# Buffering of the transposed row-shift tile in the attention phase's software pipeline

A Trainium2 kernel in Tile, reviewed for correctness before it was run.

## The reference

~~~python
import numpy as np
import jax
import jax.numpy as jnp
def _softmax(x, axis=-1):
    return jax.nn.softmax(x, axis=axis)
def _gelu(x):
    return jax.nn.gelu(x, approximate=True)
def _silu(x):
    return jax.nn.silu(x)
def _sigmoid(x):
    return jax.nn.sigmoid(x)
def _layernorm(x, axis=-1, eps=1e-05):
    m = jnp.mean(x, axis=axis, keepdims=True)
    v = jnp.var(x, axis=axis, keepdims=True)
    return (x - m) / jnp.sqrt(v + eps)
def _scatter_add(tgt, idx, src, axis=0):
    return tgt.at[idx].add(src)
def _segment_sum(src, seg, n):
    return jax.ops.segment_sum(src, seg, n)
kernel_name = 'mk_sandwich_d1_jaxref_r4_4a7449'
def setup_inputs(seed: int=0):
    np.random.seed(seed)
    _w = jnp.asarray
    def _L0_attn_setup():
        import jax, jax.numpy as jnp
        import numpy as np
        import math
        HIDDEN = 512
        NUM_HEADS = 16
        HEAD_SIZE = HIDDEN // NUM_HEADS
        BATCH = 2
        SEQ = 512
        key = jax.random.key(seed)
        k_x, k_wq, k_bq, k_wo, k_bo = jax.random.split(key, 5)
        scale_in = 1.0 / math.sqrt(HIDDEN)
        return {'x': jax.random.normal(k_x, (BATCH, SEQ, HIDDEN), dtype=jnp.float32), 'Wqkv': jax.random.normal(k_wq, (HIDDEN, 3 * HIDDEN), dtype=jnp.float32) * scale_in, 'bqkv': jax.random.normal(k_bq, (3 * HIDDEN,), dtype=jnp.float32) * 0.01, 'Wo': jax.random.normal(k_wo, (HIDDEN, HIDDEN), dtype=jnp.float32) * scale_in, 'bo': jax.random.normal(k_bo, (HIDDEN,), dtype=jnp.float32) * 0.01}
    _L0_attn_in = _L0_attn_setup()
    def _L0_ffn_setup():
        import jax, jax.numpy as jnp
        import numpy as np
        ZERO_POINT = 128.0
        def _dequant(wq, scale):
            return (wq.astype(jnp.float32) - ZERO_POINT) * scale[:, None]
        key = jax.random.key(seed)
        ks = jax.random.split(key, 7)
        H, I = (512, 2048)
        B, S = (2, 512)
        hidden_state = jax.random.normal(ks[0], (B, S, H), dtype=jnp.float32)
        gate_w = jax.random.randint(ks[1], (I, H), 0, 64, dtype=jnp.int32)
        up_w = jax.random.randint(ks[2], (I, H), 0, 64, dtype=jnp.int32)
        down_w = jax.random.randint(ks[3], (H, I), 0, 64, dtype=jnp.int32)
        gate_scale = jax.random.uniform(ks[4], (I,), dtype=jnp.float32) * 0.02
        up_scale = jax.random.uniform(ks[5], (I,), dtype=jnp.float32) * 0.02
        down_scale = jax.random.uniform(ks[6], (H,), dtype=jnp.float32) * 0.02
        return {'hidden_state': hidden_state, 'gate_w': gate_w, 'gate_scale': gate_scale, 'up_w': up_w, 'up_scale': up_scale, 'down_w': down_w, 'down_scale': down_scale}
    _L0_ffn_in = _L0_ffn_setup()
    _d = {'L0_attn_x': _L0_attn_in['x'], 'L0_attn_Wqkv': _L0_attn_in['Wqkv'], 'L0_attn_bqkv': _L0_attn_in['bqkv'], 'L0_attn_Wo': _L0_attn_in['Wo'], 'L0_attn_bo': _L0_attn_in['bo'], 'L0_ffn_gate_w': _L0_ffn_in['gate_w'], 'L0_ffn_gate_scale': _L0_ffn_in['gate_scale'], 'L0_ffn_up_w': _L0_ffn_in['up_w'], 'L0_ffn_up_scale': _L0_ffn_in['up_scale'], 'L0_ffn_down_w': _L0_ffn_in['down_w'], 'L0_ffn_down_scale': _L0_ffn_in['down_scale']}
    _x0 = _d['L0_attn_x']
    _d['L0_attn_x'] = jax.random.normal(jax.random.fold_in(jax.random.key(seed), 1), (4, 1024, 512), dtype=_x0.dtype)
    del _x0
    return _d
def reference(L0_attn_x, L0_attn_Wqkv, L0_attn_bqkv, L0_attn_Wo, L0_attn_bo, L0_ffn_gate_w, L0_ffn_gate_scale, L0_ffn_up_w, L0_ffn_up_scale, L0_ffn_down_w, L0_ffn_down_scale):
    def _L0_attn_ref(x, Wqkv, bqkv, Wo, bo):
        import jax, jax.numpy as jnp
        import numpy as np
        import math
        HIDDEN = 512
        NUM_HEADS = 16
        HEAD_SIZE = HIDDEN // NUM_HEADS
        BATCH = 2
        SEQ = 512
        b, s, _ = x.shape
        kqv = x @ Wqkv + bqkv
        kqv = kqv.reshape(b, s, 3, NUM_HEADS, HEAD_SIZE)
        q = kqv[:, :, 0]
        k = kqv[:, :, 1]
        v = kqv[:, :, 2]
        scores = jnp.einsum('bsnh,btnh->bnst', k, q) / math.sqrt(HEAD_SIZE)
        ones = jnp.ones_like(scores)
        scores = jnp.triu(scores) + -10000.0 * jnp.tril(ones, k=-1)
        attn = jax.nn.softmax(scores, axis=2)
        out = jnp.einsum('bnkq,bknh->bqnh', attn, v)
        out = out.reshape(b, s, NUM_HEADS * HEAD_SIZE)
        return out @ Wo + bo
    def _L0_ffn_ref(hidden_state, gate_w, gate_scale, up_w, up_scale, down_w, down_scale):
        import jax, jax.numpy as jnp
        import numpy as np
        ZERO_POINT = 128.0
        def _dequant(wq, scale):
            return (wq.astype(jnp.float32) - ZERO_POINT) * scale[:, None]
        Wg = _dequant(gate_w, gate_scale)
        Wu = _dequant(up_w, up_scale)
        Wd = _dequant(down_w, down_scale)
        g = jnp.einsum('bsh,ih->bsi', hidden_state, Wg)
        u = jnp.einsum('bsh,ih->bsi', hidden_state, Wu)
        h = jax.nn.silu(g) * u
        return jnp.einsum('bsi,hi->bsh', h, Wd)
    x = L0_attn_x
    x = x + _layernorm(_L0_attn_ref(_layernorm(x, axis=-1), L0_attn_Wqkv, L0_attn_bqkv, L0_attn_Wo, L0_attn_bo), axis=-1)
    x = x + _layernorm(_L0_ffn_ref(_layernorm(x, axis=-1), L0_ffn_gate_w, L0_ffn_gate_scale, L0_ffn_up_w, L0_ffn_up_scale, L0_ffn_down_w, L0_ffn_down_scale), axis=-1)
    return x
_drawn_inputs = setup_inputs
def setup_inputs(seed=0):
    import zlib
    import numpy as np
    out = dict(_drawn_inputs(seed))
    spreads = {}
    factors = {}
    for name, (base, spread) in spreads.items():
        noise = np.random.default_rng([zlib.crc32(name.encode()), seed]).standard_normal(out[name].shape)
        drawn = base * np.exp(spread * noise) if base else spread * noise
        out[name] = jnp.asarray(drawn.astype(out[name].dtype))
    for name, factor in factors.items():
        out[name] = (out[name] * factor).astype(out[name].dtype)
    return out
~~~

## The kernel before

This version passed the check below.

~~~python
import math
from contextlib import ExitStack
import concourse.bass as bass
import concourse.tile as tile
from concourse import mybir
from concourse.bass import ts
from concourse.masks import make_identity
from concourse._compat import with_exitstack
F32 = mybir.dt.float32
F32R = mybir.dt.float32r
BF16 = mybir.dt.bfloat16
I32 = mybir.dt.int32
AF = mybir.ActivationFunctionType
ALU = mybir.AluOpType
AX = mybir.AxisListType
P = 128
MASKED = -10000.0
ZERO_POINT = 128.0
EPS = 1e-5
EXACT = 4096.0 - ZERO_POINT
@with_exitstack
def tile_attn_ffn_sandwich(
    ctx: ExitStack,
    tc: tile.TileContext,
    x: bass.AP,
    wqkv: bass.AP,
    bqkv: bass.AP,
    wo: bass.AP,
    bo: bass.AP,
    gate_wt: bass.AP,
    gate_s: bass.AP,
    up_wt: bass.AP,
    up_s: bass.AP,
    down_wt: bass.AP,
    down_s: bass.AP,
    out: bass.AP,
):
    nc = tc.nc
    B, S, H = x.shape
    I = gate_wt.shape[1]
    HC = H // P
    D = 32
    HPB = P // D
    NJ = S // P
    NT = B * NJ
    IC = I // P
    GT = 4
    RSQ = 1.0 / math.sqrt(D)
    IB = 256
    pre = {}
    keep = ctx.enter_context(tc.tile_pool(name="keep", bufs=1))
    dram = ctx.enter_context(
        tc.tile_pool(name="between", bufs=1, space=bass.MemoryType.DRAM)
    )
    x2 = dram.tile([B, S, H], F32, tag="x2", name="x2")
    ident = keep.tile([P, P], F32, tag="ident", name="ident")
    make_identity(nc, ident)
    minus_half = keep.tile([P, 1], F32, tag="minus_half", name="minus_half")
    nc.gpsimd.memset(minus_half, -0.5)
    def mean_rstd(pool, tiles, name):
        n = len(tiles)
        mv = pool.tile([P, n, 2], F32, tag="mv", name=f"mv_{name}")
        for i, t in enumerate(tiles):
            st = pool.tile([P, 6], F32, tag="st", name=f"st_{name}_{i}")
            nc.vector.bn_stats(st, t)
            nc.vector.bn_aggr(mv[:, i, :], st)
        rs = pool.tile([P, n], F32, tag="rs", name=f"rs_{name}")
        nc.gpsimd.tensor_scalar_add(rs, mv[:, :, 1], EPS)
        nc.gpsimd.tensor_tensor(
            mv[:, :, 1], rs, minus_half.to_broadcast((P, n)), ALU.pow
        )
        return mv
    def normalized(dst, src, mv, i):
        nc.vector.tensor_scalar(
            dst, src, mv[:, i, 0:1], mv[:, i, 1:2], ALU.subtract, ALU.mult
        )
    with ExitStack() as actx:
        pctx = actx.enter_context(ExitStack())
        wproj = pctx.enter_context(tc.tile_pool(name="a_proj", bufs=1))
        pxn = pctx.enter_context(tc.tile_pool(name="a_xn", bufs=2))
        def right(name, bufs):
            return actx.enter_context(tc.tile_pool(name=name, bufs=bufs, side="right"))
        e1, e2, e3, p4 = right("a_e1", 1), right("a_e2", 2), right("a_e3", 3), right("a_4", 4)
        cpool = right("a_w", 1)
        p1, p2, p3 = right("a_1", 1), right("a_2", 2), right("a_3", 3)
        ppt = right("a_pt", 5)
        ps_st = actx.enter_context(
            tc.tile_pool(name="a_st", bufs=1, space=bass.MemoryType.PSUM)
        )
        ps_big = actx.enter_context(
            tc.tile_pool(name="a_big", bufs=2, space=bass.MemoryType.PSUM)
        )
        ps_acc = actx.enter_context(
            tc.tile_pool(name="a_acc", bufs=1, space=bass.MemoryType.PSUM)
        )
        wsrc = wqkv.rearrange("(c p) n -> p c n", p=P)
        w_in = {}
        def load_w(hb, parts):
            for which in parts:
                t = wproj.tile([P, HC, P], F32, tag=f"w{which}{hb}", name=f"w{which}{hb}")
                o = which * H + hb * P
                nc.scalar.dma_start(t, wsrc[:, :, o : o + P])
                w_in[which, hb] = t
        wo_sb = cpool.tile([P, HC, H], F32, tag="wo", name="wo_sb")
        b_sb = cpool.tile([P, 3 * HC], F32, tag="b_in", name="b_sb")
        bo_sb = e1.tile([P, H], F32, tag="bo", name="bo_sb")
        nc.scalar.dma_start(b_sb, bqkv)
        load_w(0, range(2))
        rest = [lambda: load_w(0, [2])]
        for hb in range(1, HC):
            rest += [lambda hb=hb, k=k: load_w(hb, [k]) for k in range(3)]
        rest += [
            lambda: nc.scalar.dma_start(wo_sb, wo.rearrange("(c p) n -> p c n", p=P)),
            lambda: nc.scalar.dma_start(bo_sb, bo.to_broadcast((P, H))),
        ]
        bq_sb = cpool.tile([P, HC], F32, tag="bq", name="bq_sb")
        nc.vector.tensor_scalar_mul(bq_sb, b_sb[:, :HC], RSQ)
        ident_bf = cpool.tile([P, P], BF16, tag="ident_bf", name="ident_bf")
        nc.vector.tensor_copy(ident_bf, ident)
        bound = cpool.tile([P, P], F32, tag="bound", name="bound")
        nc.gpsimd.memset(bound, 3.0e38)
        nc.gpsimd.affine_select(
            out=bound, in_=bound, compare_op=ALU.is_ge, fill=MASKED, base=0,
            pattern=[[-1, P]], channel_multiplier=1,
        )
        zero = cpool.tile([P, 1], F32, tag="zero", name="zero")
        nc.gpsimd.memset(zero, 0.0)
        masked = cpool.tile([P, 1], F32, tag="masked", name="masked")
        nc.gpsimd.memset(masked, MASKED)
        ones = cpool.tile([P, D], F32, tag="ones", name="ones")
        nc.gpsimd.memset(ones, 1.0)
        ones_bf = cpool.tile([P, P], BF16, tag="ones_bf", name="ones_bf")
        nc.gpsimd.memset(ones_bf, 1.0)
        sel = cpool.tile([P, P], BF16, tag="sel", name="sel")
        nc.gpsimd.memset(sel, 0.0)
        for h in range(HPB):
            nc.gpsimd.memset(sel[h * D : h * D + 3, h * D : (h + 1) * D], 1.0)
        behind = e1.tile([P, S], F32, tag="behind", name="behind")
        nc.gpsimd.iota(
            behind, pattern=[[-1, S]], base=S - 1, channel_multiplier=0,
            allow_small_or_imprecise_dtypes=True,
        )
        least = [
            cpool.tile([P, 4, HPB], F32, tag=f"least{g}", name=f"least{g}")
            for g in range(S // 512)
        ]
        for g, t in enumerate(least):
            nc.gpsimd.memset(t, -MASKED)
        nc.gpsimd.affine_select(
            out=least[-1], in_=least[-1], compare_op=ALU.is_gt, fill=3.0e38,
            base=4 * P - 1, pattern=[[-P, 4], [0, HPB]], channel_multiplier=-1,
        )
        wide = [
            cpool.tile([P, 4, HPB, D], BF16, tag=f"wide{k}", name=f"wide{k}")
            for k in range(2)
        ]
        for t in wide:
            nc.gpsimd.memset(t, 0.0)
        blocks = [
            src[r * P : (r + 1) * P, k * 512 : (k + 1) * 512]
            for src in (gate_wt, up_wt, down_wt)
            for r in range(src.shape[0] // P)
            for k in range(src.shape[1] // 512)
        ]
        fits = keep.tile([1, 1], I32, tag="fits", name="fits")
        greatest = keep.tile([P, len(blocks)], F32, tag="greatest", name="greatest")
        actx.enter_context(
            tc.manual_schedule(
                engines={
                    mybir.EngineType.PE, mybir.EngineType.Activation,
                    mybir.EngineType.DVE, mybir.EngineType.Pool, mybir.EngineType.SP,
                }
            )
        )
        G = S // 512
        steps = [(b, hb, g) for b in range(B) for hb in range(HC) for g in range(G)]
        at = {}
        n_periods = 0
        for step in steps:
            at[step] = n_periods
            n_periods += 4 * (step[2] + 1)
        LEAD = 12
        state = {}
        later = []
        def by_columns(out, pairs):
            for c, (lhsT, rhs) in enumerate(pairs):
                for k in range(P // D):
                    nc.tensor.matmul(
                        out[k * D : (k + 1) * D, :],
                        lhsT=lhsT[:, k * D : (k + 1) * D],
                        rhs=rhs,
                        start=(c == 0),
                        stop=(c == len(pairs) - 1),
                    )
        def maxima(step, jj, k, halves, alone=False):
            b, hb, g = step
            if ("nm", step) not in state:
                state["nm", step] = e3.tile(
                    [P, 2, 4, HPB], F32, tag="nm", name=f"nm_{b}_{hb}_{g}"
                )
            nm = state["nm", step]
            qT, kT = state["q", b, hb], state["k", b, hb]
            j = 4 * g + jj
            n = min((j + 1) * P - 512 * k, 512)
            for u in halves:
                pool, tag = (ps_st, "st") if alone and u else (ps_big, "big")
                sc = pool.tile(
                    [P, 2, 512], F32, tag=tag,
                    name=f"sc_{b}_{hb}_{j}_{k}_{u}",
                )
                for h in (2 * u, 2 * u + 1):
                    nc.tensor.matmul(
                        sc[:, h % 2, :n],
                        lhsT=qT[h * D : (h + 1) * D, ts(j, P)],
                        rhs=kT[h * D : (h + 1) * D, 512 * k : 512 * k + n],
                        start=True,
                        stop=True,
                    )
                if k == g:
                    nc.vector.tensor_tensor(
                        sc[:, :, n - P : n], sc[:, :, n - P : n],
                        bound.unsqueeze(1).to_broadcast((P, 2, P)), ALU.min,
                    )
                nc.vector.tensor_reduce(
                    nm[:, k, jj, 2 * u : 2 * u + 2], sc[:, :, :n], AX.X, ALU.max, negate=True
                )
        def shift_parts(step):
            g = step[2]
            nm = state["nm", step]
            m = nm[:, 0]
            if g:
                nc.vector.tensor_tensor(m, m, nm[:, 1], ALU.min)
            nc.vector.tensor_tensor(m, m, least[g], ALU.min)
            w = wide[g % 2]
            nc.vector.tensor_copy(w[:, :, :, 0], m)
            nc.vector.tensor_tensor(m, m, w[:, :, :, 0], ALU.subtract)
            nc.vector.tensor_copy(w[:, :, :, 1], m)
            nc.vector.tensor_tensor(w[:, :, :, 2], m, w[:, :, :, 1], ALU.subtract)
        def shift_rows(step):
            b, hb, g = step
            w = wide[g % 2]
            pm = ps_big.tile([P, 4, P], BF16, tag="big", name=f"pm_{b}_{hb}_{g}")
            for jj in range(4):
                nc.tensor.transpose(
                    pm[:, jj, :], w[:, jj].rearrange("p h d -> p (h d)"), ident_bf
                )
            mT = p3.tile([P, 512], BF16, tag="mT", name=f"mT_{b}_{hb}_{g}")
            nc.scalar.copy(mT, pm.rearrange("p j n -> p (j n)"))
            state["mT", step] = mT
        def masked_part(step):
            b, hb, g = step
            mT, vl = state["mT", step], state["vl", b, hb]
            pb = ps_big.tile([P, 512], F32, tag="big", name=f"pb_{b}_{hb}_{g}")
            nc.tensor.matmul(pb, lhsT=sel, rhs=mT, start=True, stop=True)
            t1 = e2.tile([P, 512], F32, tag="t1", name=f"t1_{b}_{hb}_{g}")
            nc.scalar.activation(t1, pb, AF.Exp, bias=masked)
            t2 = e2.tile([P, 512], F32, tag="t2", name=f"t2_{b}_{hb}_{g}")
            def counts():
                if g == G - 1:
                    nc.gpsimd.memset(t1[:, 511:512], 0.0)
                nc.gpsimd.tensor_tensor(t2, behind[:, ts(g, 512)], t1, ALU.mult)
            def sums():
                nc.gpsimd.tensor_tensor(t1, t1, vl[:, 512 * g + 1 : 512 * g + 513], ALU.mult)
            later.extend((counts, sums))
            state["extra", step] = t1, t2
        def weights(step, c, halves):
            b, hb, g = step
            qT, kT, mT = state["q", b, hb], state["k", b, hb], state["mT", step]
            q0 = max(c * P, 512 * g)
            n = 512 * (g + 1) - q0
            st = {}
            for u in halves:
                pool, tag = (ps_big, "big") if u and len(halves) > 1 else (ps_st, "st")
                st[u] = pool.tile([P, 2, 512], F32, tag=tag, name=f"st_{b}_{hb}_{g}_{c}_{u}")
            heads = [h for u in halves for h in (2 * u, 2 * u + 1)]
            for h in heads:
                nc.tensor.matmul(
                    st[h // 2][:, h % 2, :n],
                    lhsT=ones_bf[h * D : h * D + 3, :],
                    rhs=mT[h * D : h * D + 3, 512 - n :],
                    start=True,
                    stop=False,
                )
            for h in heads:
                nc.tensor.matmul(
                    st[h // 2][:, h % 2, :n],
                    lhsT=kT[h * D : (h + 1) * D, ts(c, P)],
                    rhs=qT[h * D : (h + 1) * D, q0 : q0 + n],
                    start=False,
                    stop=True,
                )
            for u in halves:
                pT = ppt.tile([P, 2, 512], F32, tag="pT", name=f"pT_{b}_{hb}_{g}_{c}_{u}")
                nc.scalar.activation(pT[:, :, :n], st[u][:, :, :n], AF.Exp)
                if c >= 4 * g:
                    nc.gpsimd.affine_select(
                        out=pT[:, :, :P], in_=pT[:, :, :P], compare_op=ALU.is_ge, fill=0.0,
                        base=0, pattern=[[0, 2], [1, P]], channel_multiplier=-1,
                    )
                state["pT", step, c, u] = pT
        def values(step, c):
            b, hb, g = step
            v = state["vt", b, hb]
            n = 512 * (g + 1) - max(c * P, 512 * g)
            first, last = c == 0, c == 4 * g + 3
            if first:
                for t in ("po", "pd"):
                    state[t] = ps_acc.tile([P, 512], F32, tag=t, name=f"{t}_{b}_{hb}_{g}")
            pT = [state.pop(("pT", step, c, u)) for u in range(2)]
            for t in ("po", "pd"):
                for h in range(HPB):
                    nc.tensor.matmul(
                        state[t][h * D : (h + 1) * D, 512 - n :],
                        lhsT=v[:, c, h * D : (h + 1) * D] if t == "po" else ones,
                        rhs=pT[h // 2][:, h % 2, :n],
                        start=first,
                        stop=last,
                    )
        def finish(step):
            b, hb, g = step
            if g == 0:
                state["o", b, hb] = p2.tile(
                    [P, S], F32, tag=f"o{hb}", name=f"o_{b}_{hb}"
                )
            o = state["o", b, hb]
            t1, t2 = state.pop(("extra", step))
            nc.vector.tensor_tensor(t2, state["pd"], t2, ALU.add)
            nc.vector.tensor_tensor(t1, state["po"], t1, ALU.add)
            def divide(k):
                nc.vector.reciprocal(t2[:, ts(k, P)], t2[:, ts(k, P)])
                nc.gpsimd.tensor_tensor(
                    o[:, ts(4 * g + k, P)], t1[:, ts(k, P)], t2[:, ts(k, P)], ALU.mult
                )
            for k in range(4):
                later.append(lambda k=k: divide(k))
        def ln_load(b, j):
            xr = e3.tile([P, H], F32, tag="xr", name=f"xr_{b}_{j}")
            nc.sync.dma_start(xr, x[b, j * P : (j + 1) * P, :])
            state["xr", b, j] = xr
        def ln_stats(b, j):
            state["mv", b, j] = mean_rstd(p4, [state["xr", b, j]], f"a{b}_{j}")
        def ln_norm(b, j):
            xn = e2.tile([P, H], F32, tag="xn", name=f"xn_{b}_{j}")
            normalized(xn, state.pop(("xr", b, j)), state.pop(("mv", b, j)), 0)
            state["xn", b, j] = xn
        def ln_turn(b, j):
            if j == 0:
                state["xnT", b] = pxn.tile([P, HC, S], F32, tag="xnT", name=f"xnT_{b}")
            xn = state.pop(("xn", b, j))
            pt = ps_big.tile([P, HC, P], F32, tag="big", name=f"xt_{b}_{j}")
            for c in range(HC):
                nc.tensor.transpose(pt[:, c, :], xn[:, ts(c, P)], ident)
            nc.scalar.copy(state["xnT", b][:, :, ts(j, P)], pt)
        def project(b, hb, which, q):
            xnT = state["xnT", b]
            name = "qkv"[which], b, hb
            if name not in state:
                state[name] = (p3 if which < 2 else p1).tile(
                    [P, S], F32, tag=f"in{which}", name=f"in_{b}_{hb}_{which}"
                )
            pq = ps_big.tile([P, 256], F32, tag="big", name=f"pq_{b}_{hb}_{which}_{q}")
            by_columns(pq, [(w_in[which, hb][:, c, :], xnT[:, c, ts(q, 256)]) for c in range(HC)])
            t = state[name][:, ts(q, 256)]
            if which == 0:
                nc.scalar.activation(t, pq, AF.Identity, bias=bq_sb[:, hb : hb + 1], scale=RSQ)
            else:
                bias = b_sb[:, which * HC + hb : which * HC + hb + 1]
                nc.scalar.activation(t, pq, AF.Identity, bias=bias)
        def turn_v(b, hb, half):
            if half == 0:
                state["vt", b, hb] = p2.tile([P, NJ, P], F32, tag="vt", name=f"vt_{b}_{hb}")
            vT = state["v", b, hb]
            pv = ps_big.tile([P, 4, P], F32, tag="big", name=f"pv_{b}_{hb}_{half}")
            for i in range(4):
                nc.tensor.transpose(pv[:, i, :], vT[:, ts(4 * half + i, P)], ident)
            nc.vector.tensor_copy(state["vt", b, hb][:, 4 * half : 4 * half + 4, :], pv)
        def later_v(b, hb):
            vl = e2.tile([P, S + 1], F32, tag="vl", name=f"vl_{b}_{hb}")
            state["vl", b, hb] = vl
            nc.gpsimd.memset(vl[:, S : S + 1], 0.0)
            nc.vector.tensor_tensor_scan(
                vl[:, S - 1 :: -1], state.pop(("v", b, hb))[:, ::-1],
                zero.to_broadcast((P, S)), 0.0, ALU.add, ALU.add,
            )
        def project_out(b, j, half):
            if half == 0:
                xo = e2.tile([P, H], F32, tag="xo", name=f"xo_{b}_{j}")
                nc.sync.dma_start(xo, x[b, j * P : (j + 1) * P, :])
                state["y"] = e2.tile([P, H], F32, tag="y", name=f"y_{b}_{j}"), xo
            y, xo = state["y"]
            py = ps_big.tile([P, 256], F32, tag="big", name=f"py_{b}_{j}_{half}")
            by_columns(
                py, [(state["o", b, c][:, ts(j, P)], wo_sb[:, c, ts(half, 256)]) for c in range(HC)]
            )
            nc.vector.tensor_tensor(y[:, ts(half, 256)], py, bo_sb[:, ts(half, 256)], ALU.add)
            if half == 1:
                state["ymv", b, j] = mean_rstd(p4, [y], f"o{b}_{j}"), y, xo
        def store_out(b, j):
            mv, y, xo = state.pop(("ymv", b, j))
            normalized(y, y, mv, 0)
            nc.gpsimd.tensor_tensor(xo, xo, y, ALU.add)
            nc.sync.dma_start(x2[b, j * P : (j + 1) * P, :], xo)
        def look_load(n):
            if n < len(blocks):
                state["look", n] = e2.tile([P, 512], I32, tag="look", name=f"look_{n}")
                nc.sync.dma_start(state["look", n], blocks[n])
        def look(n):
            nc.vector.tensor_reduce(
                greatest[:, n : n + 1], state.pop(("look", n)), AX.X, ALU.max,
                apply_absolute_value=True,
            )
            look_load(n + 1)
        def ffn_begin():
            pctx.close()
            pool = ctx.enter_context(tc.tile_pool(name="pre", bufs=1))
            tiles = {
                "gs": [P, IC], "us": [P, IC], "ds": [P, H], "rows": [P, GT, H],
                "hi": [P, HC, GT * P], "lo": [P, HC, GT * P],
                "g": [P, HC, IB], "u": [P, HC, IB], "d": [P, IB // P, H],
            }
            for k, shape in tiles.items():
                dtype = F32 if k in ("gs", "us", "ds", "rows") else F32R
                pre[k] = pool.tile(shape, dtype, tag=f"pre_{k}", name=f"pre_{k}")
            raw = actx.enter_context(tc.tile_pool(name="a_raw", bufs=1))
            for i in range(GT):
                nc.sync.dma_start(pre["rows"][:, i, :], x2[0, i * P : (i + 1) * P, :])
            for k, src in (
                ("g", gate_wt.rearrange("(c p) i -> p c i", p=P)[:, :, :IB]),
                ("u", up_wt.rearrange("(c p) i -> p c i", p=P)[:, :, :IB]),
                ("d", down_wt.rearrange("(k p) h -> p k h", p=P)[:, : IB // P, :]),
            ):
                state["raw", k] = raw.tile(tiles[k], I32, tag=f"raw_{k}", name=f"raw_{k}")
                nc.sync.dma_start(state["raw", k], src)
            nc.sync.dma_start(pre["gs"], gate_s)
            nc.sync.dma_start(pre["us"], up_s)
            nc.sync.dma_start(pre["ds"], down_s.to_broadcast((P, H)))
        def ffn_stage(i):
            if i < GT:
                row = pre["rows"][:, i, :]
                xn = e2.tile([P, H], F32, tag="xn", name=f"xn2_{i}")
                normalized(xn, row, mean_rstd(p4, [row], f"f{i}"), 0)
                state["xn2", i] = xn
            if i > 0:
                xn = state.pop(("xn2", i - 1))
                pt = ps_big.tile([P, HC, P], F32, tag="big", name=f"xt2_{i - 1}")
                for c in range(HC):
                    nc.tensor.transpose(pt[:, c, :], xn[:, ts(c, P)], ident)
                hi, lo = (pre[k][:, :, ts(i - 1, P)] for k in ("hi", "lo"))
                nc.scalar.copy(hi, pt)
                nc.vector.tensor_tensor(lo, pt, hi, ALU.subtract)
            if i < 3:
                k = "gud"[i]
                nc.vector.tensor_scalar_add(pre[k], state.pop(("raw", k)), -ZERO_POINT)
        def check_weights():
            pf = ps_big.tile([P, P], F32, tag="big", name="pf")
            most = p4.tile([P, 1], F32, tag="most", name="most")
            nc.vector.tensor_reduce(most, greatest, AX.X, ALU.max)
            nc.tensor.transpose(pf[:1, :], most, ident)
            top = p4.tile([1, 1], F32, tag="top", name="top")
            nc.vector.tensor_reduce(top, pf[:1, :], AX.X, ALU.max)
            nc.vector.tensor_scalar(fits, top, EXACT, None, ALU.is_le)
        FULL = 1.75
        lanes = {k: [] for k in ("qk", "v", "out")}
        whole = {k: [] for k in ("rows", "ln", "turn")}
        emitted = {}
        def put(lane, cost, due, ready, f, *args):
            lane.append((cost, due, ready, f, args))
        def count(what):
            emitted[what] = emitted.get(what, 0) + 1
        def in_piece(b, hb, which, q):
            project(b, hb, which, q)
            count(("v" if which == 2 else "qk", b, hb))
        def ln_stage(b, j):
            if j < NJ:
                ln_load(b, j)
            if 0 <= j - 1 < NJ:
                ln_stats(b, j - 1)
            if 0 <= j - 2 < NJ:
                ln_norm(b, j - 2)
            if 0 <= j - 3 < NJ:
                ln_turn(b, j - 3)
            count(("ln", b))
        def turn_piece(b, hb, half):
            turn_v(b, hb, half)
            if half:
                later_v(b, hb)
        def out_piece(b, j, half):
            if half == 0 and ("ymv", b, j - 1) in state:
                store_out(b, j - 1)
            project_out(b, j, half)
        NQ = S // 256
        for b in range(B):
            here, after = at[b, 0, 0], at[b, 0, 0] + n_periods // B
            for j in range(NJ + 3):
                put(whole["ln"], 0, here - 24, lambda p, t=here - 46: p >= t, ln_stage, b, j)
            for hb in range(HC):
                i = at[b, hb, 0]
                for q in range(NQ):
                    for which in range(2):
                        put(lanes["qk"], FULL, i - LEAD - 1,
                            lambda p, b=b, i=i: p >= i - 24 and emitted.get(("ln", b)) == NJ + 3,
                            in_piece, b, hb, which, q)
                early = 2 if (b, hb) == (B - 1, HC - 1) else 0
                for q in range(NQ):
                    put(lanes["v"], FULL, i - 4 - 2 * early,
                        lambda p, b=b, i=i - early:
                            p >= i - 11 and emitted.get(("ln", b)) == NJ + 3,
                        in_piece, b, hb, 2, q)
                for half in range(2):
                    put(whole["turn"], 0, i - 2,
                        lambda p, b=b, hb=hb, n=NQ // 2 * (half + 1):
                            emitted.get(("v", b, hb), 0) >= n,
                        turn_piece, b, hb, half)
            for j in range(NJ):
                for half in range(2):
                    due = after + (36 if b == B - 2 else 15)
                    put(lanes["out"], FULL, min(due, n_periods - 1 if j < 4 else n_periods + 9),
                        lambda p, t=after - 5 if j < 4 else after + 3: p >= t,
                        out_piece, b, j, half)
            put(lanes["out"], 0.1, due, lambda p: True, store_out, b, NJ - 1)
        def heads(of, p):
            return sorted(
                (lane[0][1], k) for k, lane in of.items() if lane and lane[0][2](p)
            )
        def piece(lane):
            cost, due, ready, f, args = lane.pop(0)
            f(*args)
            return cost
        spare = [0.0]
        def rate(p):
            may = sorted(w[:2][::-1] for lane in lanes.values() for w in lane if w[2](p))
            got = total = 0.0
            for due, cost in may:
                total += cost
                got = max(got, total / max(due + 1 - p, 1))
            return got
        def fill(p, most):
            while most > 0:
                ahead = heads(lanes, p)
                if not ahead:
                    spare[0] = min(spare[0], FULL)
                    return
                due, k = ahead[0]
                if spare[0] < lanes[k][0][0] / 2 and due > p:
                    return
                spare[0] -= piece(lanes[k])
                most -= 1
        def fill_whole(p):
            ahead = heads(whole, p)
            if ahead:
                piece(whole[ahead[0][1]])
            return bool(ahead)
        while emitted.get(("ln", 0)) != NJ + 3:
            piece(whole["ln"])
            if emitted["ln", 0] >= NJ:
                rest.pop(0)()
            turned = emitted["ln", 0] - 3
            if turned > 0 and turned % 2 == 0:
                for _ in range(2):
                    piece(lanes["qk"])
        assert emitted["qk", 0, 0] == 2 * NQ
        units = []
        for step in steps:
            g = step[2]
            units += [(step, jj, 0) for jj in range(4) if g]
            units += [(step, jj, g) for jj in (3, 2, 1, 0)]
        tiles = [(step, c) for step in steps for c in range(4 * (step[2] + 1))]
        looks = iter(range(len(blocks)))
        look_load(0)
        for p in range(-LEAD, n_periods + 1):
            unit = units[p + LEAD] if p + LEAD < len(units) else None
            now = tiles[p] if 0 <= p < n_periods else None
            before = tiles[p - 1] if p >= 1 else None
            spare[0] = max(spare[0], -FULL / 2) + rate(p)
            if rest:
                rest.pop(0)()
            for u in range(2):
                if now and (unit or u == 0):
                    weights(*now, [u] if unit else range(2))
                if unit and now:
                    maxima(*unit, [1 - u])
                elif unit and u == 0:
                    maxima(*unit, range(2), alone=True)
                if later:
                    later.pop(0)()
                if u == 0:
                    if before:
                        values(*before)
                        if before[1] == 4 * before[0][2] + 3:
                            finish(before[0])
                    if not fill_whole(p) and (not now or now[1] - 4 * now[0][2] > 1):
                        fill(p, 1)
            if unit and unit[1:] == (0, unit[0][2]):
                shift_parts(unit[0])
                put(whole["rows"], 0, p, lambda q, p=p: q > p, shift_rows, unit[0])
            if now and now[1] == 1:
                put(whole["rows"], 0, p + 1, lambda q, p=p: q > p, masked_part, now[0])
            fill(p, 9)
            if p >= 0 and p % 4 != 3:
                n = next(looks, None)
                if n is not None:
                    look(n)
            if p > at[B - 1, HC - 1, 0] - LEAD and not pre and not (lanes["qk"] or lanes["v"]):
                ffn_begin()
                for i in range(GT + 1):
                    put(whole["ln"], 0, n_periods, lambda q, t=p + 3 + i: q >= t, ffn_stage, i)
                put(whole["ln"], 0, n_periods, lambda q: True, check_weights)
        for k in ("rows", "ln", "turn"):
            assert not whole[k], (k, len(whole[k]))
        while later:
            later.pop(0)()
        assert next(looks, None) is None and pre
        while lanes["out"]:
            piece(lanes["out"])
        assert not any(lanes.values()), lanes
    def ffn(exact):
        MM = F32R if exact else F32
        with ExitStack() as fctx:
            fctx.enter_context(
                tc.manual_schedule(
                    engines={
                        mybir.EngineType.PE, mybir.EngineType.Activation,
                        mybir.EngineType.DVE, mybir.EngineType.Pool,
                    }
                )
            )
            def pool(name, bufs, **kw):
                return fctx.enter_context(
                    tc.tile_pool(name=name, bufs=bufs, reuse_waits="tile", **kw)
                )
            wpool = pool("f_w", 1)
            p1 = pool("f_1", 1)
            p3 = pool("f_3", 3)
            p2 = pool("f_2", 2)
            p4 = pool("f_4", 4)
            spool = pool("f_stage", 3)
            e1 = pool("f_e", 1)
            ps_acc = pool("f_acc", 1, space=bass.MemoryType.PSUM)
            ps_gu = pool("f_gu", 4, space=bass.MemoryType.PSUM)
            gs_sb, us_sb, ds_sb = pre["gs"], pre["us"], pre["ds"]
            gw, uw, dw = [], [], []
            gsrc = gate_wt.rearrange("(c p) i -> p c i", p=P)
            usrc = up_wt.rearrange("(c p) i -> p c i", p=P)
            dsrc = down_wt.rearrange("(k p) h -> p k h", p=P)
            def load_blocks(k):
                for blocks, what, src, shape in (
                    (gw, "g", gsrc[:, :, ts(k, IB)], [P, HC, IB]),
                    (uw, "u", usrc[:, :, ts(k, IB)], [P, HC, IB]),
                    (dw, "d", dsrc[:, ts(k, IB // P), :], [P, IB // P, H]),
                ):
                    raw = spool.tile(shape, I32, tag="raw", name=f"raw_{what}{k}")
                    nc.sync.dma_start(raw, src)
                    w = wpool.tile(shape, MM, tag=f"{what}{k}", name=f"{what}{k}")
                    nc.vector.tensor_scalar_add(w, raw, -ZERO_POINT)
                    blocks.append(w)
            rows, means, xns, normed = {}, {}, {}, {}
            def load_rows(t0):
                b, j = divmod(t0, NJ)
                t = p2.tile([P, GT, H], F32, tag="x2", name=f"x2_{t0}")
                rows[t0] = [t[:, i, :] for i in range(GT)]
                for i, row in enumerate(rows[t0]):
                    nc.sync.dma_start(row, x2[b, (j + i) * P : (j + i + 1) * P, :])
            def layernorm_means(t0, tiles):
                mv = mean_rstd(p4, [rows[t0][i] for i in tiles], f"f{t0 + tiles[0]}")
                for k, i in enumerate(tiles):
                    means[t0 + i] = mv, k
            def layernorm_tile(t0, i):
                if i == 0:
                    if exact and t0 // GT % 2 == 0:
                        normed[t0] = [pre["hi"], pre["lo"]]
                    else:
                        normed[t0] = [
                            (p1 if exact else p2).tile(
                                [P, HC, GT * P], MM, tag=f"xnT2{k}", name=f"xnT2{k}_{t0}"
                            )
                            for k in range(1 + exact)
                        ]
                xn = p2.tile([P, H], F32, tag="xn2", name=f"xn2_{t0 + i}")
                normalized(xn, rows[t0][i], *means[t0 + i])
                xns[t0 + i] = xn
            def layernorm_turn(t0, i):
                xn = xns.pop(t0 + i)
                pt = ps_gu.tile([P, HC, P], F32, tag="gu", name=f"xt2_{t0 + i}")
                for c in range(HC):
                    nc.tensor.transpose(pt[:, c, :], xn[:, ts(c, P)], ident)
                parts = [t[:, :, ts(i, P)] for t in normed[t0]]
                nc.scalar.copy(parts[0], pt)
                if exact:
                    nc.vector.tensor_tensor(parts[1], pt, parts[0], ALU.subtract)
            def gate_up(t0, i):
                pg = ps_gu.tile([P, 512], F32, tag="gu", name=f"pg_{t0}_{i}")
                pu = ps_gu.tile([P, 512], F32, tag="gu", name=f"pu_{t0}_{i}")
                xnT = normed[t0]
                for dst, w in ((pg, gw), (pu, uw)):
                    for c in range(HC):
                        for k, part in enumerate(xnT):
                            nc.tensor.matmul(
                                dst,
                                lhsT=w[i * P // IB][:, c, ts(i % (IB // P), P)],
                                rhs=part[:, c, :],
                                start=(c == 0 and k == 0),
                                stop=(c == HC - 1 and k == len(xnT) - 1),
                            )
                s = p2.tile([P, 512], F32, tag="s", name=f"s_{t0}_{i}")
                nc.scalar.activation(s, pg, AF.Silu, scale=gs_sb[:, i : i + 1])
                h = (p2 if exact else p3).tile([P, 512], F32, tag="h", name=f"h_{t0}_{i}")
                nc.vector.scalar_tensor_tensor(
                    h, pu, us_sb[:, i : i + 1], s, ALU.mult, ALU.mult
                )
                if not exact:
                    return [h]
                parts = [
                    p3.tile([P, 512], F32R, tag=f"h{k}", name=f"h{k}_{t0}_{i}")
                    for k in range(2)
                ]
                nc.scalar.copy(parts[0], h)
                nc.vector.tensor_tensor(parts[1], h, parts[0], ALU.subtract)
                return parts
            acc = {}
            def down(t0, i, h, tiles=range(GT)):
                if i == 0:
                    acc[t0] = [
                        ps_acc.tile([P, H], F32, tag=f"acc{t}", name=f"acc_{t0}_{t}")
                        for t in range(GT)
                    ]
                for t in tiles:
                    for k, part in enumerate(h):
                        nc.tensor.matmul(
                            acc[t0][t],
                            lhsT=part[:, ts(t, P)],
                            rhs=dw[i * P // IB][:, i % (IB // P), :],
                            start=(i == 0 and k == 0),
                            stop=(i == IC - 1 and k == len(h) - 1),
                        )
            def empty(t0, i):
                if i == 0:
                    out_y[t0] = e1.tile([P, GT, H], F32, tag="y2", name=f"y2_{t0}"), {}
                nc.vector.tensor_tensor(out_y[t0][0][:, i, :], acc[t0][i], ds_sb, ALU.mult)
            def measure(t0, i):
                y, mv = out_y[t0]
                mv[i] = mean_rstd(p4, [y[:, i, :]], f"y{t0 + i}")
            def store(t0, i, last=False):
                y, mv = out_y[t0]
                b, j = divmod(t0 + i, NJ)
                normalized(y[:, i, :], y[:, i, :], mv[i], 0)
                add = nc.vector if last else nc.gpsimd
                add.tensor_tensor(y[:, i, :], y[:, i, :], rows[t0][i], ALU.add)
                nc.sync.dma_start(out[b, j * P : (j + 1) * P, :], y[:, i, :])
            out_y = {}
            if exact:
                for blocks, k in (gw, "g"), (uw, "u"), (dw, "d"):
                    blocks.append(pre[k])
                rows[0] = [pre["rows"][:, i, :] for i in range(GT)]
                normed[0] = [pre["hi"], pre["lo"]]
            else:
                load_rows(0)
                layernorm_means(0, range(GT))
                for i in range(GT):
                    layernorm_tile(0, i)
                    layernorm_turn(0, i)
                load_blocks(0)
            kept = []
            for t0 in range(0, NT, GT):
                for i in range(IC):
                    kept.append((t0, i, gate_up(t0, i)))
                    if t0 == 0 and i % 2 == 0 and i < IC - 2:
                        load_blocks(i // 2 + 1)
                    was, nxt = t0 - GT, t0 + GT
                    if was >= 0 and 1 <= i <= 2:
                        for t in (2 * i - 2, 2 * i - 1):
                            measure(was, t)
                    if was >= 0 and 2 <= i <= 5:
                        store(was, i - 2)
                    if nxt < NT and i == 5:
                        load_rows(nxt)
                    if nxt < NT and i == 7:
                        layernorm_means(nxt, range(GT))
                    if nxt < NT and 0 <= i - 9 < GT:
                        layernorm_turn(nxt, i - 9)
                    if nxt < NT and 0 <= i - 8 < GT:
                        layernorm_tile(nxt, i - 8)
                    if len(kept) > 1 and (nxt < NT or i < IC - 2):
                        done = kept.pop(0)
                        down(*done)
                        if done[1] == IC - 1:
                            for t in range(GT):
                                empty(done[0], t)
            t0 = NT - GT
            for t in range(GT + 1):
                if t < GT:
                    for step in kept[:-1]:
                        down(*step, [t])
                if t > 0:
                    down(*kept[-1], [t - 1])
                    if t > 1:
                        empty(t0, t - 2)
                        measure(t0, t - 2)
                    if t > 2:
                        store(t0, t - 3)
            empty(t0, GT - 1)
            measure(t0, GT - 1)
            store(t0, GT - 2)
            store(t0, GT - 1, last=True)
    all_fit = nc.values_load(fits, min_val=0, max_val=1)
    with tc.If(all_fit == 1) as branch:
        ffn(True)
    with branch.Else():
        ffn(False)
def kernel(**inputs):
    import numpy as np
    import concourse.bacc as bacc
    from concourse.bass_utils import run_bass_kernel_spmd
    a = {k: np.asarray(v) for k, v in inputs.items()}
    x = a["L0_attn_x"]
    columns = lambda v: np.ascontiguousarray(v.reshape(-1, P).T)
    row = lambda v: np.ascontiguousarray(v.reshape(1, -1))
    given = {
        "x": x,
        "wqkv": a["L0_attn_Wqkv"],
        "bqkv": columns(a["L0_attn_bqkv"]),
        "wo": a["L0_attn_Wo"],
        "bo": row(a["L0_attn_bo"]),
        "gate_wt": np.ascontiguousarray(a["L0_ffn_gate_w"].T),
        "gate_s": columns(a["L0_ffn_gate_scale"]),
        "up_wt": np.ascontiguousarray(a["L0_ffn_up_w"].T),
        "up_s": columns(a["L0_ffn_up_scale"]),
        "down_wt": np.ascontiguousarray(a["L0_ffn_down_w"].T),
        "down_s": row(a["L0_ffn_down_scale"]),
    }
    nc = bacc.Bacc("TRN2", target_bir_lowering=False, num_devices=1)
    arrays, args = {}, []
    for name, v in given.items():
        v = np.ascontiguousarray(v)
        arrays[f"in_{name}"] = v
        args.append(
            nc.dram_tensor(f"in_{name}", v.shape, mybir.dt.from_np(v.dtype), kind="ExternalInput").ap()
        )
    args.append(nc.dram_tensor("out_0", x.shape, F32, kind="ExternalOutput").ap())
    with tile.TileContext(nc) as tc:
        tile_attn_ffn_sandwich(tc, *args)
    r = run_bass_kernel_spmd(nc, [arrays], core_ids=[0])
    return r.results[0]["out_0"]
~~~

## The change

The attention phase turns each step's row shifts into a bf16 tile `mT`, which later feeds the score matmuls and the masked-part matmul. The change takes `mT` from the two-deep pool `p2` instead of the three-deep pool `p3`. The author reckons that two steps' shifts are enough to cover the pipeline's lead, so the third buffer can be given back as SBUF space. The arithmetic and the order in which instructions are issued stay as they were.

~~~diff
--- before.py
+++ after.py
@@ -243,9 +243,9 @@
             for jj in range(4):
                 nc.tensor.transpose(
                     pm[:, jj, :], w[:, jj].rearrange("p h d -> p (h d)"), ident_bf
                 )
-            mT = p3.tile([P, 512], BF16, tag="mT", name=f"mT_{b}_{hb}_{g}")
+            mT = p2.tile([P, 512], BF16, tag="mT", name=f"mT_{b}_{hb}_{g}")
             nc.scalar.copy(mT, pm.rearrange("p j n -> p (j n)"))
             state["mT", step] = mT
         def masked_part(step):
             b, hb, g = step
~~~

## The check

The check is the build for the chip, then a run in the instruction-level simulator with its race detector on. The run must end, and the outputs must be finite and agree with the reference within bounds. The ways it can end:

A. it passes
B. a data race: two accesses to the same memory (SBUF, PSUM or DRAM) that nothing orders, a PSUM bank conflict among them
C. a semaphore race: a wait that different increments can meet, or an increment or clear that is not ordered with a wait and can change what the wait sees
D. deadlock or hang: instructions wait on each other for ever, whether the build finds the cycle, the simulator stops, or the run times out
E. NaN or inf turns up in an output or on the way
F. wrong values: finite, but they differ from the reference by more than the check allows
G. a read of memory that was never written or still holds another tile's data, or an access out of bounds
H. the build refuses the kernel: no space, an operand or instruction that the hardware rules do not allow, or a check of the builder such as low-precision accumulation
I. the chip stops the program with an error

## The review, before the run

Only the pool of `mT` changes, so the Python emission order and every operand's shape and dtype are unchanged. The question is whether two slots cover the lifetimes. Under `manual_schedule` over all five engines, a slot wait that points at a later instruction would be a deadlock.

**Who touches `mT`.** ACT writes it once, in `shift_rows`: `nc.scalar.copy(mT, ...)`. PE reads it in `masked_part` (`rhs=mT`) and in every `weights` call of the step (`rhs=mT[h * D : h * D + 3, 512 - n :]`). Nothing else reads it.

**Period counts.** S = 1024 gives G = 2. A step with g=0 (call it A) has 4 periods and 4 units. A step with g=1 (B) has 8 of each. `LEAD = 12` is exactly one A+B pair. Let A_n start at t.
- A_n: `weights` runs in t..t+3. Its last unit is at t-9, so `shift_rows` comes at t-8 or later.
- B_n: `weights` runs in t+4..t+11. Its last unit is at t-1, so `shift_rows` comes at t or later.
- A_{n+1}: its last unit is at t+3, so `shift_rows` comes at t+4 or later.
- B_{n+1}: its last unit is at t+11, so `shift_rows` comes at t+12 or later.

With two slots, A_{n+1} takes A_n's slot. A_n's last score read is emitted in period t+3, and the guard `q > p` keeps the new write out of that period. B_{n+1} takes B_n's slot. B_n's last read is at t+11 and the write is at t+12 or later. Both cases are exact, with no period to spare, but both are on the right side.

**`masked_part` is the doubtful reader.** It can be delayed, because `fill_whole` issues one piece per period and `ln` or `turn` may outrank it. It sits in the same list `whole["rows"]` as `shift_rows`, and `piece` pops only the head. The put order is `shift_rows(B_n)` at t-1, `masked_part(A_n)` at t+1, `shift_rows(A_{n+1})` at t+3, `masked_part(B_n)` at t+5 and `shift_rows(B_{n+1})` at t+11. A delayed `masked_part` therefore delays the next `shift_rows` behind it and can never fall after the write that reuses its slot. This is the place that deserves the least trust, and the FIFO closes it.

**Edges.** The prologue follows the same pattern: A_0 is written at -8 or later, B_0 at 0 or later, and A_1 at 4 or later, after A_0's reads in 0..3. Batch boundaries keep the 4, 8, 4, 8 sequence. At the end there are only fewer units.

**Order on the machine.** The reusing copy also needs `pm`, whose transposes follow the old tile's matmuls on PE. The Trainium skill (TensorE: Matmul & The Clock Gate) says matmuls complete in program order. `mT` is always the moving operand, so early weight loads do not read it. Tile generates the write-after-read wait, and it points backwards. There is no cycle through `st` or `big`, because the awaited matmuls need only earlier work.

**Names and space.** In this scope `p2` is `right("a_2", 2)`; the `p2` inside `ffn` is local to that function. The tags in `p2` are `o0`..`o3`, `vt` and now `mT`, with no clash. Each `mT` is 1 KiB per partition: `p3` loses 3 KiB and `p2` gains 2 KiB, so peak use falls by 1 KiB.

**Reads of stale or unwritten data.** The copy writes all 512 columns on all 128 partitions before any read. `shift_rows` still precedes the step's first `weights` as before.

**Numerics and PSUM.** Both are untouched: the same values are written, and the same banks and start/stop flags are used.

**Later pools.** Addresses of the right-side pools move slightly. The FFN's reuse of that space is still ordered by Tile's dependencies.

Chances: A 94%, B 1%, C 0.5%, D 3%, E 0.2%, F 0.5%, G 0.4%, H 0.3%, I 0.1%.

Forecast: A

## The result

The version passed the check.

## An earlier try

An earlier version of this change deadlocked:

~~~text
DeadlockException: Deadlock detected!
Tile look_6_1261 (needed by I-1262, InstDMACopy from kernel.py::406) is waiting for a slot of tag 'look' of pool 'a_e2' (bufs=2); all of that tag's slots are held by look_4_1134, look_5_1201.
Tile vl_0_1_1165 (needed by I-1166, InstMemset from kernel.py::380) is waiting for a slot of tag 'vl' of pool 'a_e1' (bufs=1); all of that tag's slots are held by vl_0_0_638.
Tile pb_0_0_1_1224 (needed by I-1225, InstMatmult from kernel.py::254) is waiting for a slot of tag 'big' of pool 'a_big' (bufs=2); all of that tag's slots are held by sc_0_1_5_0_0_1175, sc_0_1_6_0_1_1210.
If the tiles on a line above must be live at the same time, raise bufs= for their tag or give some of them another tag.
  line 839, in kernel: with tile.TileContext(nc) as tc:
~~~

From that version to this one:

~~~diff
--- before.py
+++ after.py
@@ -244,7 +244,7 @@
                 nc.tensor.transpose(
                     pm[:, jj, :], w[:, jj].rearrange("p h d -> p (h d)"), ident_bf
                 )
-            mT = p3.tile([P, 512], BF16, tag="mT", name=f"mT_{b}_{hb}_{g}")
+            mT = p2.tile([P, 512], BF16, tag="mT", name=f"mT_{b}_{hb}_{g}")
             nc.scalar.copy(mT, pm.rearrange("p j n -> p (j n)"))
             state["mT", step] = mT
         def masked_part(step):
@@ -375,7 +375,7 @@
                 nc.tensor.transpose(pv[:, i, :], vT[:, ts(4 * half + i, P)], ident)
             nc.vector.tensor_copy(state["vt", b, hb][:, 4 * half : 4 * half + 4, :], pv)
         def later_v(b, hb):
-            vl = e1.tile([P, S + 1], F32, tag="vl", name=f"vl_{b}_{hb}")
+            vl = e2.tile([P, S + 1], F32, tag="vl", name=f"vl_{b}_{hb}")
             state["vl", b, hb] = vl
             nc.gpsimd.memset(vl[:, S : S + 1], 0.0)
             nc.vector.tensor_tensor_scan(
~~~

## Why

**`mT` with two slots.** S = 1024 gives G = 2, so a head block takes 4 periods (step A, g=0) and then 8 (step B, g=1). `LEAD = 12` is one such pair. Let A start at period t.

- A is read by `weights` in t..t+3. The next A's last unit is at t+3. Its `shift_rows` is queued with `lambda q, p=p: q > p`, so it comes at t+4 or later.
- B is read in t+4..t+11. The next B's last unit is at t+11, so its `shift_rows` comes at t+12 or later.

Two slots alternate A, B, A, B. Each new `nc.scalar.copy(mT, ...)` therefore comes in code after every `weights` read of the tile it replaces.

The other reader, `masked_part`, can be delayed when `fill_whole` picks another lane. It is queued in `whole["rows"]` at t+1 for A and t+5 for B, ahead of the `shift_rows` that reuses its slot (t+3 and t+11). `lane.pop(0)` keeps that order. On the machine, the wait of the ACT copy on earlier PE matmuls is Tile's to generate, and it points backwards.

**The earlier try.** Its difference from this version has two lines. Putting only `vl` back to `e2` gives the kernel before, which passed. The one-slot `vl` is therefore the cause. No `mT` tile appears in that tool message.

The place can be counted:

- `look(n)` loads block n+1 and skips periods with p % 4 = 3. So `look_4_1134` is issued at p=4, `look_5_1201` at p=5 and `look_6_1261` at p=6.
- Units 17 and 18 (p + 12) give `sc_0_1_5_0_0_1175` at p=5 and `sc_0_1_6_0_1_1210` at p=6.
- `vl_0_1_1165` lies between 1134 and 1175, so it is emitted at p=5.
- `masked_part` of step (0,0,1) is queued at p=5 and emitted at p=6. There it makes `pb_0_0_1_1224`.

The holder `vl_0_0_638` comes first in code. The waiter is the memset of `vl_0_1` on Pool at p=5. After it comes `sums` of step (0,0,1), which `masked_part` puts into `later`. `sums` is the last reader of `vl_0_0` and also runs on Pool. Under the manual order the memset waits for a release that stands behind it in its own queue.

The other two lines of the message follow from this. DVE stops at the scan, which writes into the same `vl_0_1` tile and has no slot to write to until that memset gets one. Behind the scan are the reductions that free `look_4`, `look_5` and the two `sc` tiles. SP then waits for a `look` slot, and PE waits for a `big` slot for `pb_0_0_1`.

With two slots, `vl` of block hb+2 is written at t+13 or later (t+11 for the last block, through `early`). The last `sums` on the tile it replaces is queued at about t+6 and popped soon after.

**Small slips (not run).** A one-slot `mT` would put B's copy, where it is emitted at t, ahead of A's reads in t+1..t+3. Those periods' exponentials stand behind that copy on ACT, and PE needs them to free `st`. A lead longer by one period could emit the next A's copy in t+3, between the two `weights` halves of that period. Whether that ends in a cycle is not settled here.

**Not settled.** No run shows `mT` with one slot, and none shows whether the two-slot version is slower or faster than the three-slot one.

## On a chip

The pass does not show that the chip's `Exp` and `Silu` come close enough to the reference: the Trainium skill (ScalarE: Activation LUTs) gives measured `exp` errors of up to 165 ULP, and how the simulator evaluates these functions is not shown. The speed with two `mT` slots on a chip is also open; nothing shown measures it.

## The review in hindsight

The forecast was right. The deciding step was the period count with the exact edge, "Both cases are exact, with no period to spare", together with the remark that `masked_part` and `shift_rows` share one FIFO. That FIFO closes the only reader that could drift late.

One sentence is too broad: "a slot wait that points at a later instruction would be a deadlock". A forward wait across engines closes a cycle only if the later instruction depends on the waiter, directly or through some chain, for example of data waits, slot waits and fixed engine order. The earlier try with `vl` shows the clear form, in which the waiting memset and the last reader are both on Pool. The verdict did not rest on that sentence, because both `mT` waits point backwards.

## What to carry to other kernels

When a tile's buffer count is cut in a software pipeline with fixed engine order, list for each slot the emission point of the last reader and of the write that reuses the slot, including readers deferred through queues such as `later`. Check that every reusing write comes after that last reader in code; here that held with no period to spare. The order in code does not by itself order two engines on the machine: the wait between reader and reusing write must still be there, and here Tile generates it. One slot too few can show up as a wait for a release that stands behind the waiter, as with the one-slot `vl`, and the tool message can then also list slot waits that are only a consequence.
